# A change to a kernel

A Trainium2 kernel in raw Bass. Each change is traced through the code before it is run; then its result is given, and at the end why.

## The inputs

From the reference program:

~~~python
kernel_name = 'mk_cond_resid_d4_seqx_r2_8e56ab'
~~~

The reference program's inputs, by name, type and shape:

~~~text
x: float32 [2, 2048, 512]
cond_1024: float32 [2, 512]
L0_cond_W1: float32 [512, 512]
L0_cond_b1: float32 [512]
L0_cond_W2: float32 [512, 512]
L0_cond_b2: float32 [512]
L1_cond_Wx: float32 [512, 512]
L1_cond_Wh: float32 [512, 512]
L1_cond_b: float32 [512]
L2_cond_W_router: float32 [8, 1024]
L2_cond_router_bias: float32 [8]
L2_cond_s_w1: float32 [2, 1024, 512]
L2_cond_s_w3: float32 [2, 1024, 512]
L2_cond_s_w2: float32 [2, 512, 1024]
L2_cond_r_w1: float32 [8, 512, 512]
L2_cond_r_w2: float32 [8, 512, 512]
L3_cond_W: float32 [512, 1024]
L3_cond_b: float32 [512]
L3_cond_alpha: float32 [512]
~~~

## The kernel

This version passes the check below. Parts that the changes do not touch are left out, as marked.

~~~python
from contextlib import ExitStack
import numpy as np
import concourse.bass as bass
from concourse import mybir
ALU = mybir.AluOpType
ACT = mybir.ActivationFunctionType
AX = mybir.AxisListType
F32 = mybir.dt.float32
F32R = mybir.dt.float32r
F16 = mybir.dt.float16
I32 = mybir.dt.int32
P = 128
BATCH, TIME, D = 2, 2048, 512
KD = D // P
SEGS = 32
STEPS = TIME // SEGS
LANES = SEGS * BATCH
TOKENS = BATCH * TIME
CHUNK_STEPS = 4
CW = CHUNK_STEPS * LANES
CHUNKS = TOKENS // CW
TOL = 2.0 ** -19
EXPERTS = 8
GW = 512
# ... lines 25 to 29 left out
def scan_layer(nc, name, src, x_in, x_out, cond, ident, ones, warm, rough, leaky, parts, gate=None, ready=None):
    WARM, ROUGH = warm // CHUNK_STEPS, rough // CHUNK_STEPS
    PK = KD // parts
    own = [slice(h * PK, (h + 1) * PK) for h in range(parts)]
# ... lines 34 to 36 left out
    with ExitStack() as ctx:
        sb = lambda n, s, d=F32: ctx.enter_context(nc.sbuf_tensor(f"{name}_{n}", s, d))
        sems = []
        def sem(n):
            sems.append(nc.alloc_semaphore(name=f"{name}_{n}"))
            return sems[-1]
        psum = lambda n, s: ctx.enter_context(nc.psum_tensor(f"{name}_{n}", s, F32))
# ... lines 44 to 53 left out
            scale, inv_scale = sb("scale", [P, 1]), sb("inv_scale", [P, 1])
# ... lines 55 to 62 left out
        acc = [psum(f"acc{i}", [P, KD, CW]) for i in range(2)]
# ... lines 64 to 67 left out
        if gate:
# ... lines 69 to 79 left out
            inv, scl, fac = gate["inv"], gate["scl"], gate["fac"]
# ... lines 81 to 126 left out
        with nc.Block() as block:
# ... lines 128 to 182 left out
            def _(pe):
                def gate_rows(x, w):
                    for k in range(KD):
                        mm = nc.tensor.matmul(pg[0][0:BATCH, :], x[:, k, :], w[:, k, :], start=(k == 0), stop=(k == KD - 1))
                    mm.then_inc(row_mm, 1)
                def gate_turns():
                    for m in range(KD):
                        mm = nc.tensor.matmul(pg[1][:, BATCH * m:BATCH * m + BATCH], grow[:, m * P:(m + 1) * P], ident[0:BATCH, 0:BATCH], start=True, stop=True)
# ... lines 191 to 195 left out
                if gate:
# ... lines 197 to 208 left out
                    for k in range(KD):
                        mm = nc.tensor.matmul(pg[2][0:BATCH, 0:EXPERTS], cond[:, k, :], wrt[:, k, :], start=(k == 0), stop=(k == KD - 1))
# ... lines 211 to 218 left out
                def bulk(q, p, m, rough):
# ... lines 220 to 229 left out
                    cols = slice(m * P, (m + 1) * P)
                    for k in range(KD):
                        for w, x in (((wx_hi, x_hi),) if rough else ((wx_hi, x_hi), (wx_lo, x_hi), (wx_hi, x_lo))):
                            mm = nc.tensor.matmul(acc[p][:, m, :], w[:, k, cols], x[p][:, k, :],
                                                  start=(not gate and m % 2 == 0 and k == 0 and x is x_hi and w is wx_hi), stop=False, skip_group_check=True)
                    if not gate:
                        mm = nc.tensor.matmul(acc[p][:, m, :], b2[:, cols], ones16, start=False, stop=False, skip_group_check=True)
                    if m == KD - 1:
                        mm.then_inc(bulk_done, 1)
                def chunk(q, p, c, o, u, ahead):
                    rough = rough_chunk(q)
                    for j in range(CHUNK_STEPS):
# ... lines 242 to 244 left out
                        def state(ms, ks, w, h, last=False):
                            for m in range(*ms.indices(KD)):
                                for k in range(*ks.indices(KD)):
                                    mm = nc.tensor.matmul(out[m], w[:, k, m * P:(m + 1) * P], h[:, k, at:at + LANES], start=False,
# ... lines 249 to 298 left out
            def _(act):
# ... lines 300 to 335 left out
                def chunk(q, p, c, o, u, ahead):
                    for j in range(CHUNK_STEPS):
                        s = q * CHUNK_STEPS + j
                        cols = slice(j * LANES, (j + 1) * LANES)
# ... lines 340 to 380 left out
            def _(dve):
                done = [0]
                def link(ins):
                    done[0] += 1
                    ins.then_inc(w_chain, 1)
                    dve.wait_ge(w_chain, done[0])
# ... lines 387 to 471 left out
                def chunk(q, p, c, o, u, ahead):
                    for j in range(CHUNK_STEPS):
                        s = q * CHUNK_STEPS + j
                        at = 0 if is_first(c, j) else BATCH
                        cols = slice(j * LANES, (j + 1) * LANES)
# ... lines 477 to 495 left out
                        if o is not None:
                            if j == 0:
                                wait_alone(dve, stored[p], (u + 1) * 16, 16)
                            add = nc.vector.tensor_tensor(xo[p][:, :, cols], xs_chunk(c)[:, :, cols], hist[p][:, :, cols], ALU.add)
# ... lines 500 to 563 left out
HID = 16
# ... lines 565 to 570 left out
SLOT_TILES = (2 * TOKENS + EXPERTS * (P - 1)) // P
SLOTS = SLOT_TILES * P
TILES = TOKENS // P
GROUP_TILES = GW // P
NORMS_S, NORMS_R = 12, 16
PART_GROUPS = 4
ORDER = ((7, 0, 1, 2), (3, 4, 5, 6))
RETURNS = (1, 2, 0, 7)
EARLY = ((4, 8), (5, 9), (0, 10), (1, 10), (2, 11), (3, 11), (7, 12))
ROUGH_CHUNK, ROUGH_STEPS, ROUGH_AT = 2, 28, 35
# ... lines 581 to 585 left out
ROWS_RING = 4
# ... lines 587 to 590 left out
def row_ring(keep, t):
    half = t % ROWS_RING
# ... lines 593 to 621 left out
def shared_part(nc, src, part, keep, x_in, x_out, dram):
    first_part = part == 0
    arena, ident = keep["arena"], keep["ident"]
    inv, scl, fac = keep["inv"], keep["scl"], keep["fac"]
    gsel, slots = keep["gsel"], keep["slots"]
    group = ORDER[part]
    slot = lambda gl: (gl + part) % 2
    ITEMS = PART_GROUPS * HID
    hidden = (lambda i: (i + 1) % HID) if first_part else (lambda i: i)
    LOADED = HID if first_part else HID - 1
    load_tile = lambda q: hidden(q + HID - LOADED)
    with ExitStack() as ctx:
        sb = lambda n, s, d=F32: ctx.enter_context(nc.sbuf_tensor(f"sh{part}_{n}", s, d))
        sem = lambda n: ctx.enter_context(nc.semaphore(f"sh{part}_{n}"))
        psum = lambda n, s: ctx.enter_context(nc.psum_tensor(f"sh{part}_{n}", s, F32))
# ... lines 637 to 649 stand in the diff
            at[0] += 2 * words
            if dtype != F16:
                a = a.bitcast(dtype)
# ... lines 653 to 655 left out
        x_loaded = [sem("x_loaded0"), sem("x_loaded1")]
        xh_ready, xl_ready = sem("xh_ready"), sem("xl_ready")
        p1_filled, p1_free, sig_ready = sem("p1_filled"), sem("p1_free"), sem("sig_ready")
# ... lines 659 to 665 stand in the diff
            la_hi, la_lo = (scratch(KD * GW // 2, "p (k t) -> p k t", F16, k=KD) for _ in range(2))
            turned = scratch(GROUP_TILES * D, "p (j c) -> p j c", F16, j=GROUP_TILES)
            T3 = [P, TILES, EXPERTS]
# ... lines 669 to 690 left out
            at[0] = EBASE + 4 * KD * CW + 2 * KD * GW
            at_lane = [scratch(LISTED * P // 2, "p (i n) -> p i n", F16, i=LISTED) for _ in range(2)]
            in_tile = [scratch(LISTED * (SLOT_TILES + 1) // 2, "p (i n) -> p i n", F16, i=LISTED) for _ in range(2)]
            assert at[0] <= EBASE + 4 * KD * CW + 2 * KD * GW + 2 * GROUP_TILES * D
# ... lines 695 to 698 left out
            const_in, zeroed, list_ready, list_used, listed = sem("const_in"), sem("zeroed"), sem("list_ready"), sem("list_used"), sem("listed")
        else:
            xold = scratch(2 * KD * CW, "p (c k n) -> p c k n", c=2, k=KD)
# ... lines 702 to 712 stand in the diff
        CHOSEN = 13
        COUNTED = CHOSEN + 9
# ... lines 715 to 725 left out
        def split_at(j):
            last = matrix_end(order[j])
            return E_AT + j if last is None else (PART_GROUPS - 1) * HID + (last - 1) + 2
        def stage_load(q):
            if q < LOADED:
                return src["shared_w"][load_tile(q)], TILE
            q -= LOADED
# ... lines 733 to 735 left out
                return src["norms_r"][q].rearrange("p r n -> p (r n)"), MATRIX
            return src["routed_w"][order[q - NORMS_R]], MATRIX
        STAGES = LOADED + (NORMS_R + 2 * EXPERTS if first_part else 2)
# ... lines 739 to 747 stand in the diff
        tile_cols = lambda b, j: b[:, j // 2, :, (j % 2) * P:(j % 2) * P + P]
        with nc.Block() as block:
            @block.sync
            def _(sp):
# ... lines 752 to 757 left out
                    sp.dma_start(stage[q % 2][:, 0:words], what).then_inc(stage_in[q % 2], 16)
                def load_x(gl):
                    if gl >= 2:
# ... lines 761 to 768 stand in the diff
                    if a:
                        sp.wait_ge(la_lo_ready, KD * a)
                    if a == LOOKS - 1:
# ... lines 772 to 774 left out
                def turn_look(a, k):
                    if a and k == 0:
                        sp.wait_ge(xt_stored, 16 * a)
                    for half, (x, ready) in enumerate(((la_hi, la_hi_ready), (la_lo, la_lo_ready))):
                        sp.wait_ge(ready, KD * a + k + 1)
                        c = half * D + k * P
                        sp.dma_start_transpose(turned[:, :, c:c + P], x[:, k, :]).then_inc(row_turned, 16)
                def store_look(a):
                    sp.wait_ge(row_turned, 16 * 2 * KD * (a + 1))
                    sp.dma_start(dram["xt"][a * GW:(a + 1) * GW, :].rearrange("(j p) c -> p j c", p=P), turned).then_inc(xt_stored, 16)
                def load_old(gl):
                    if gl:
                        sp.wait_ge(old_out, 16 * gl)
                    sp.dma_start(xold, x_out[2 * RETURNS[gl]:2 * RETURNS[gl] + 2].rearrange("c p k n -> p c k n")).then_inc(old_in, 16)
                def finished(g):
# ... lines 790 to 792 left out
                    else:
                        sp.wait_ge(old_out, 16 * (RETURNS.index(g) + 1))
                def load_pair(v):
                    c, half = ROUGH_CHUNK + v // 2, v % 2
# ... lines 797 to 801 left out
                    sp.dma_start(scan["z"][v % 2], x_out[c][:, :, half * 2 * LANES:(half + 1) * 2 * LANES]).then_inc(z_in[v % 2], 16)
                def load_chunks(g):
                    sp.wait_ge(h_used, (PART_GROUPS - 1) * HID + (4 * (g + 1) * KD * CW - 1) // (2 * TILE) + 1)
# ... lines 805 to 811 stand in the diff
                    sp.dma_start(brow[:], src["l3_b"]).then_inc(b_in, 16)
                    sp.dma_start(decay[:], src["l3_alpha"]).then_inc(b_in, 16)
                if first_part:
# ... lines 815 to 818 left out
                for n in range(ITEMS):
                    gl, i = divmod(n, HID)
                    if n + LEAD + 1 < (LOADED if first_part else STAGES):
# ... lines 822 to 831 left out
                    if first_part:
# ... lines 833 to 838 left out
                        elif a is not None:
                            store_look(a)
                        if NORM_AT - AHEAD <= n < NORM_AT - AHEAD + NORMS_R:
                            load_stage(LOADED + n - (NORM_AT - AHEAD))
# ... lines 843 to 853 stand in the diff
                        v, second_step = divmod(n - (ROUGH_AT - 2), 2)
                        if 0 <= v < ROUGH_STEPS // 2 and not second_step:
                            load_pair(v)
                        for g, item in EARLY:
                            if n == (PART_GROUPS - 1) * HID + item:
                                load_chunks(g)
                if first_part:
                    sp.wait_ge(stored[0], 16 * (PART_GROUPS // 2))
# ... lines 862 to 865 left out
                else:
                    sp.wait_ge(old_out, 16 * PART_GROUPS)
            @block.tensor
            def _(pe):
                def first(n):
# ... lines 871 to 877 stand in the diff
                        u = 2 * n + half
                        if u >= P1:
                            pe.wait_ge(p1_free, u - P1 + 1)
                        if first_part and n == 0:
                            pe.wait_ge(lead_done, half + 1)
                        j = 0
                        for k in range(KD):
                            if first_part and u == 0:
                                pe.wait_ge(xl_ready, k + 1)
                            hi = w0 + half * PIECE + k * P
                            for w, x in ((hi, xh), (hi + TILE, xh), (hi, xl)):
                                mm = nc.tensor.matmul(p1[u % P1][:], arena[:, w:w + P], x[slot(gl)][:, :, k, :], start=(j == 0), stop=(j == 3 * KD - 1))
                                j += 1
                        mm.then_inc(p1_filled, 1)
                def second(n):
                    gl, i = divmod(n, HID)
# ... lines 894 to 896 left out
                    if i == 0 and gl:
                        pe.wait_ge(p2_free, KD * gl)
                    w0 = hidden(i) * 2 * TILE + 2 * PIECE
                    for m in range(KD):
                        hi = w0 + m * P
# ... lines 902 to 916 stand in the diff
                        pe.wait_ge(px_free, a)
                    else:
                        pe.wait_ge(wr_ready, 1)
                    for t in range(GROUP_TILES):
                        i = 0
                        for k in range(KD):
                            for x, w in ((la_hi, wr_hi), (la_hi, wr_lo), (la_lo, wr_hi)):
                                mm = nc.tensor.matmul(px[:, t * EXPERTS:(t + 1) * EXPERTS], x[:, k, t * P:(t + 1) * P], w[:, k, :],
                                                      start=(i == 0), stop=(i == 3 * KD - 1))
                                i += 1
                    mm.then_inc(px_filled, 1)
                def spread_max(links, w, turn):
                    pe.wait_ge(chain, links + 2 * turn)
                    if turn == 0:
                        mm = nc.tensor.matmul(px[0:w, 0:P], mxs[:, 0:w], ident[:], start=True, stop=True)
                    else:
                        mm = nc.tensor.matmul(px[:, P:P + w], full[0:w, :], diag[0:w, 0:w], start=True, stop=True)
                    mm.then_inc(hop, 1)
                def rough_step(s):
# ... lines 936 to 942 left out
                    for m in range(KD):
                        cols = slice(m * P, (m + 1) * P)
# ... lines 945 to 947 left out
                    for m in range(KD):
                        nc.tensor.matmul(acc[:, m, :], b2[:, m * P:(m + 1) * P], scan["ones16"][:, 0:LANES], start=False, stop=False, skip_group_check=True)
                    for m in range(KD):
                        for k in range(KD):
                            mm = nc.tensor.matmul(acc[:, m, :], scan["wr_hi"][:, k, m * P:(m + 1) * P], scan["h_hi"][:, k, BATCH:], start=False,
                                                  stop=(k == KD - 1), skip_group_check=True)
                    mm.then_inc(pre_ready, 1)
                if first_part:
                    pe.wait_ge(zeroed, 1)
                for n in range(ITEMS):
# ... lines 958 to 970 stand in the diff
                        pe.wait_ge(chain, 2)
                        nc.tensor.matmul(px[:, P:P + 1], keep["ones"][0:1, :], lk_mx[0:1, 1:2], start=True, stop=True).then_inc(hop, 1)
                    if first_part and n == ROUTE_AT + 2:
                        pe.wait_ge(chain, CHOSEN)
                        for h in range(2):
                            mm = nc.tensor.matmul(px[:, h * P:(h + 1) * P], both[:, h * 16:(h + 1) * 16, :].rearrange("p t e -> p (t e)"), full, start=True, stop=True)
                        mm.then_inc(hop, 1)
                    if first_part and n == ROUTE_AT + 4:
                        pe.wait_ge(chain, COUNTED)
                        for h in range(2):
                            nc.tensor.matmul(px[:, 0:264], counts[:, h, :], offset[:, h, :], start=(h == 0), stop=False)
                        nc.tensor.matmul(px[:, 0:256], upper, both.rearrange("p t e -> p (t e)"), start=False, stop=True).then_inc(hop, 1)
                    u = n - (ROUTE_AT + 8) - 1
                    if first_part and 0 <= u < LISTS:
                        pe.wait_ge(list_ready, u + 1)
                        for i in range(LISTED):
                            mm = nc.tensor.matmul(px[:, 0:SLOT_TILES], at_lane[u % 2][:, i, :], in_tile[u % 2][:, i, 0:SLOT_TILES],
                                                  start=(u == 0 and i == 0), stop=(u == LISTS - 1 and i == LISTED - 1))
                        mm.then_inc(list_used, 1)
                    if first_part and 1 <= n - SCALE_AT <= 2:
# ... lines 991 to 998 stand in the diff
                def split_tile(q):
                    if q >= LEAD:
# ... lines 1001 to 1003 left out
                    nc.scalar.activation(arena[:, w0:w0 + 2 * PIECE], raw[:, 0:2 * PIECE], ACT.Copy, scale=scl[:, 1:2])
                    nc.scalar.activation(arena[:, w0 + 2 * PIECE:w0 + TILE], raw[:, 2 * PIECE:TILE], ACT.Copy, scale=scl[:, 2:3]).then_inc(stage_hi, 1)
                def split_matrix(j):
                    q = LOADED + NORMS_R + j
                    act.wait_ge(stage_in[q % 2], in_stage(q))
                    if j == 0:
                        act.wait_ge(chain, ROUTED + 8)
                        act.wait_ge(xt_stored, 16 * LOOKS)
                    last = matrix_end(order[j])
                    if last is not None:
                        act.wait_ge(h_used, (PART_GROUPS - 1) * HID + last)
                    w0 = RBASE + order[j] * 2 * MATRIX
                    col = 4 + order[j] % 2
                    nc.scalar.activation(arena[:, w0:w0 + MATRIX], stage[q % 2][:], ACT.Copy, scale=scl[:, col:col + 1]).then_inc(stage_hi, 1)
# ... lines 1018 to 1047 left out
                for n in range(ITEMS):
# ... lines 1049 to 1056 left out
                    nc.scalar.copy(h_hi[n % 2][:], full_h[n % 2][:]).then_inc(hh_ready, 1)
                    if n + AHEAD < LOADED:
                        split_tile(n + AHEAD)
                    if first_part:
# ... lines 1061 to 1064 left out
                        elif a is not None:
# ... lines 1066 to 1069 left out
                    elif n == MAX_AT + 5:
                        act.wait_ge(stage_in[LOADED % 2], in_stage(LOADED))
                        act.wait_ge(chain, 6)
                        nc.scalar.activation(scan["wr_hi"][:], wr_raw, ACT.Copy, scale=lk_scale[:, 0:1]).then_inc(wr_hi_ready, 1)
# ... lines 1074 to 1085 stand in the diff
                        act.wait_ge(h_used, ITEMS - 4)
                        for k in range(KD):
                            nc.scalar.copy(scan["x_hi"][c % 2][:, k, :], scan["xs"][:, c, k, :]).then_inc(split_done, 1)
                if first_part:
                    for j in range(2 * EXPERTS):
                        if split_at(j) >= ITEMS:
# ... lines 1092 to 1095 left out
            def _(dve):
                done = [0]
                part_lead = 1 if first_part else 0
                def link(ins):
                    done[0] += 1
                    ins.then_inc(chain, 1)
                    dve.wait_ge(chain, done[0])
# ... lines 1103 to 1122 left out
                def split_x(gl, k):
                    dve.wait_ge(xh_ready, KD * (gl - part) + k + 1)
                    nc.vector.scalar_tensor_tensor(xl[slot(gl)][:, :, k, :], xres[slot(gl)][:, :, k, :], scl[:, 0:1], xh[slot(gl)][:, :, k, :],
                                                   ALU.mult, ALU.subtract).then_inc(xl_ready, 1)
# ... lines 1127 to 1132 left out
                def routed_scales(turn):
# ... lines 1134 to 1138 left out
                    elif turn == 1:
                        dve.wait_ge(hop, 3)
                        link(nc.vector.tensor_reduce(row[0:2, :], px[0:2, 0:P], AX.X, ALU.max))
                        link(nc.vector.tensor_scalar(diag[0:2, 0:2], ident[0:2, 0:2], row[0:2, 0:1], None, ALU.mult))
                    else:
                        dve.wait_ge(hop, 4)
# ... lines 1145 to 1151 stand in the diff
                def choose(turn):
                    one = (one1, one2)[turn]
                    link(nc.vector.tensor_reduce(top, sel, AX.X, ALU.max))
# ... lines 1155 to 1158 left out
                    if turn == 0:
                        link(nc.vector.scalar_tensor_tensor(sel, one1, -1e30, sel, ALU.mult, ALU.add))
# ... lines 1161 to 1188 left out
                def spots_of():
                    link(nc.vector.tensor_tensor(sel, place[:, 0:256].rearrange("p (t e) -> p t e", e=EXPERTS), every(base), ALU.add))
                    for c, one in enumerate((one1, one2)):
                        link(nc.vector.tensor_tensor(key, sel, one, ALU.mult))
                        link(nc.vector.tensor_reduce(spot_f[:, c, :], key, AX.X, ALU.add))
                    link(nc.vector.tensor_copy(slots[:], spot_f))
                def lanes_of():
                    link(nc.vector.tensor_single_scalar(part_i, slots[:], 127, ALU.bitwise_and))
                    link(nc.vector.tensor_copy(part_f, part_i))
                    link(nc.vector.tensor_tensor(whole_f, spot_f, part_f, ALU.subtract))
                def list_part(u):
                    if u >= 2:
                        dve.wait_ge(list_used, u - 1)
                    for i in range(LISTED):
                        c, t = divmod(u * LISTED + i, TILES)
# ... lines 1204 to 1216 stand in the diff
                                                   la_hi[:, k, :].rearrange("p (c n) -> p c n", c=2), ALU.mult, ALU.subtract).then_inc(la_lo_ready, 1)
                def scores(a):
                    dve.wait_ge(px_filled, a + 1)
                    nc.vector.scalar_tensor_tensor(s[:, GROUP_TILES * a:GROUP_TILES * (a + 1), :], px[:, 0:GROUP_TILES * EXPERTS].rearrange("p (t e) -> p t e", e=EXPERTS),
                                                   fac[:, 5:6], keep["lt"][:].unsqueeze(1).broadcast_to([P, GROUP_TILES, EXPERTS]), ALU.mult, ALU.add).then_inc(logits_out, 1)
# ... lines 1222 to 1228 stand in the diff
                    dve.wait_ge(h_used, HID * (gl + 1))
                    if first_part and gl == 0:
# ... lines 1231 to 1237 stand in the diff
                        dve.wait_ge(px_free, LOOKS)
                        dve.wait_ge(xt_stored, 16 * LOOKS)
                        dve.wait_ge(const_in, 32)
                        link(nc.vector.tensor_tensor(sel, s, every(bias), ALU.add))
                        choose(0)
                    elif step == 1:
                        choose(1)
                        link(nc.vector.tensor_tensor(both, one1, one2, ALU.add))
                    elif step == 2:
# ... lines 1247 to 1318 left out
                def rough_sum(s):
# ... lines 1320 to 1324 left out
                    nc.vector.tensor_tensor(scan["gz"], scan["gz"], scan["hd"][:, :, BATCH:], ALU.add).then_inc(arg_ready, 1)
# ... lines 1326 to 1329 left out
                if first_part:
# ... lines 1331 to 1335 left out
                    split_tile(1)
                    dve.wait_ge(wr_hi_ready, 1)
                    nc.vector.scalar_tensor_tensor(wr_lo[:], wrx[:], scl[:, 3:4], wr_hi[:], ALU.mult, ALU.subtract).then_inc(wr_ready, 1)
# ... lines 1339 to 1346 stand in the diff
                    dve.wait_ge(p1_filled, 2 * n + 1)
                    nc.vector.scalar_tensor_tensor(half_h[n % 2][:], sig[n % 2][:], 2.0 ** -41, p1[2 * n % P1][:], ALU.mult, ALU.mult).then_inc(p1_free, 1)
                    dve.wait_ge(p1_filled, 2 * n + 2)
                    dve.wait_ge(p1_free, 2 * n + 1)
                    nc.vector.tensor_tensor(full_h[n % 2][:], half_h[n % 2][:], p1[(2 * n + 1) % P1][:], ALU.mult).then_inc(p1_free, 1)
                    if 4 <= i < 4 + KD and gl + 1 < PART_GROUPS:
                        split_x(gl + 1, i - 4)
                    dve.wait_ge(hh_ready, n + 1)
                    nc.vector.tensor_tensor(h_lo[n % 2][:], full_h[n % 2][:], h_hi[n % 2][:], ALU.subtract).then_inc(h_ready, 1)
# ... lines 1356 to 1364 stand in the diff
                        split_tile(n + AHEAD)
                    if first_part:
# ... lines 1367 to 1370 left out
                        elif a is not None:
# ... lines 1372 to 1376 left out
                        if n == SCALE_AT:
                            dve.wait_ge(stage_done, LOADED + NORMS_R)
                        if 0 <= n - SCALE_AT <= 2:
                            routed_scales(n - SCALE_AT)
                        for j in range(2 * EXPERTS):
# ... lines 1382 to 1389 stand in the diff
                            rough_left(rough)
                        v, half = divmod(n - (ROUGH_AT - 2), 2)
                        if 0 <= v < ROUGH_STEPS // 2 and half:
                            for clip in (True, False):
                                rough_input(v, clip)
                if not first_part:
                    dve.wait_ge(h_used, ITEMS - 2)
# ... lines 1397 to 1405 left out
            def _(pool):
                if first_part:
# ... lines 1408 to 1412 left out
                    pool.wait_ge(p1_filled, 2 * (PART_GROUPS - 1) * HID)
# ... lines 1414 to 1416 left out
                else:
                    nc.gpsimd.memset(b2[:], 0.0).then_inc(b_zeroed, 1)
                    for i in range(2):
                        pool.wait_ge(keep["y_stored"][i], Y_STORED[i])
                    for number in range(8 * PART_GROUPS):
# ... lines 1422 to 1428 stand in the diff
def add_shared(nc, keep, part, slot):
    for m in range(KD):
        x = keep["xres"][slot][:, :, m, :]
        nc.vector.scalar_tensor_tensor(x, keep["p2"][m][:].rearrange("p (c n) -> p c n", c=2), keep["fac"][:, 1:2], x, ALU.mult, ALU.add
                                       ).then_inc(keep["p2_free"][part], 1)
def store_last(sp, keep, part, x_out):
    slot, c = (PART_GROUPS - 1 + part) % 2, 2 * ORDER[part][-1]
    sp.wait_ge(keep["p2_free"][part], KD * PART_GROUPS)
# ... lines 1437 to 1440 left out
def routed_part(nc, src, keep, x_in, x_out, dram):
    arena, ident16, fac = keep["arena"], keep["ident16"], keep["fac"]
# ... lines 1443 to 1447 left out
    with ExitStack() as ctx:
        sb = lambda n, s, d=F32: ctx.enter_context(nc.sbuf_tensor(f"ro_{n}", s, d))
        sem = lambda n: ctx.enter_context(nc.semaphore(f"ro_{n}"))
        psum = lambda n, s, d=F32: ctx.enter_context(nc.psum_tensor(f"ro_{n}", s, d))
# ... lines 1452 to 1456 left out
        pf, py = [psum(f"pf{i}", [P, D]) for i in range(2)], [psum(f"py{i}", [P, D]) for i in range(2)]
        rows_in = keep["rows_in"]
        stage_in, x_loaded, xh_ready, xl_ready = sem("stage_in"), sem("x_loaded"), sem("xh_ready"), sem("xl_ready")
        f_done, g_done, hh_ready, hs_ready, s_done, y_ready = (sem(n) for n in ("f_done", "g_done", "hh_ready", "hs_ready", "s_done", "y_ready"))
        xt_in, ht_in = keep["xt_in"], [sem("ht_in0"), sem("ht_in1")]
        stored = keep["y_stored"]
        with nc.Block() as block:
# ... lines 1464 to 1503 left out
            def _(pe):
                def product(out, a, e, w0):
                    i = 0
                    for k in range(KD):
                        for lhs, w in ((0, 0), (0, MATRIX), (D, 0)):
                            mm = nc.tensor.matmul(out, a[:, lhs + k * P:lhs + (k + 1) * P],
# ... lines 1510 to 1518 left out
                def second(t, e):
                    pe.wait_ge(ht_in[t % 2], 16 * (t // 2 + 1))
                    if t >= 2:
                        pe.wait_ge(y_ready, t - 1)
                    product(py[t % 2][:], ht[t % 2], e, 2 * MATRIX).then_inc(s_done, 1)
# ... lines 1524 to 1532 left out
            def _(act):
                def leave(t):
# ... lines 1535 to 1541 stand in the diff
                        act.wait_ge(hs_ready, t - 1)
                    nc.scalar.activation(h[t % 2], pf[t % 2][:], ACT.Gelu, scale=fac[:, 2:3]).then_inc(g_done, 1)
                    act.wait_ge(g_done, t + 1)
                    if t >= 2:
                        act.wait_ge(ht_in[t % 2], 16 * (t // 2))
                    nc.scalar.activation(hs[t % 2][:, 0:D], h[t % 2], ACT.Copy, scale=fac[:, 3:4]).then_inc(hh_ready, 1)
                    if t >= LAG:
                        leave(t - LAG)
                    if SPLIT_AT <= t < SPLIT_AT + KD:
                        act.wait_ge(x_loaded, 16)
                        nc.scalar.activation(xh[:, :, t - SPLIT_AT, :], xres[:, :, t - SPLIT_AT, :], ACT.Copy, scale=scl[:, 0:1]).then_inc(xh_ready, 1)
# ... lines 1553 to 1565 left out
def build(nc, src, out, x2, x3, dram):
    with ExitStack() as ctx:
        sb = lambda n, s, d=F32: ctx.enter_context(nc.sbuf_tensor(n, s, d))
        ident, ones, ident16 = sb("ident", [P, P]), sb("ones", [4, P]), sb("ident16", [P, P], F16)
        cond, lt, wrx = sb("cond", [P, KD, BATCH]), sb("lt", [P, EXPERTS]), sb("wrx", [P, KD, EXPERTS])
        sums = sb("sums", [P, NORMS_S + NORMS_R, KD])
        inv, scl, fac = sb("inv", [P, 6]), sb("scl", [P, 6]), sb("fac", [P, 6])
# ... lines 1573 to 1578 left out
        sem = lambda n: ctx.enter_context(nc.semaphore(n))
        pair = lambda n, d: [sm(f"{n}{i}", [P, 2, KD, CW], d) for i in range(2)]
        base = nc.sbuf_base
        keep = {**kept, "spent": spent, "x2_stored": x2_stored, "cond": cond, "ident": ident, "ones": ones, "arena": sm("arena", [P, ARENA], F16),
# ... lines 1583 to 1587 left out
                "p2": [ctx.enter_context(nc.psum_tensor(f"p2_{i}", [P, GW], F32)) for i in range(KD)], "p2_free": [sem(f"p2_free{i}") for i in range(2)],
# ... lines 1589 to 1622 left out
    before = each(np.less.outer(e, e).T)
# ... lines 1624 to 1659 left out
~~~

## The check

Each version is built for the chip and then run in the instruction-level simulator with its race detector on. The run must end, and the outputs must be finite and agree with the reference within bounds. A version can fail by a data race, a semaphore race, a deadlock, NaN or inf, wrong values, a read of memory that it has not written, or a refusal by the build. The simulator fills memory that was never written with NaN and refuses most reads of bytes that still belong to an earlier tile.

## Change 1, to the kernel above

~~~diff
--- before.py
+++ after.py
@@ -637,13 +637,13 @@
         stage, xres, xh, xl = (keep[n] for n in ("stage", "xres", "xh", "xl"))
         sig = [sb(f"sig{i}", [P, GW]) for i in range(2)]
         half_h = [sb(f"half_h{i}", [P, GW]) for i in range(2)]
-        full_h = [sb(f"full_h{i}", [P, GW]) for i in range(2)]
+        full_h = half_h
         h_hi = [sb(f"h_hi{i}", [P, GW], F16) for i in range(2)]
         h_lo = [sb(f"h_lo{i}", [P, GW], F16) for i in range(2)]
-        P1 = 3 if first_part else 2
+        P1 = 3
         p1 = [psum(f"p1_{i}", [P, GW]) for i in range(P1)]
         p2 = keep["p2"]
-        px = psum("px", [P, GW])
+        px = psum("px" if first_part else "acc", [P, GW])
         at = [EBASE]
         def scratch(words, dims=None, dtype=F32, **sizes):
             a = arena[:, at[0]:at[0] + 2 * words]
@@ -659,7 +659,8 @@
         hh_ready, h_ready, h_used = sem("hh_ready"), sem("h_ready"), sem("h_used")
         p2_free = keep["p2_free"][part]
         stored, STORED = keep["stored"], 0 if first_part else 16 * (PART_GROUPS // 2)
-        px_filled, px_free = sem("px_filled"), sem("px_free")
+        if first_part:
+            px_filled, px_free = sem("px_filled"), sem("px_free")
         chain, hop = sem("chain"), sem("hop")
         if first_part:
             la = scratch(2 * KD * CW, "p (c k n) -> p c k n", c=2, k=KD)
@@ -702,11 +703,13 @@
             ya, yb = [scratch(D) for _ in range(2)], [scratch(D) for _ in range(2)]
             y_in = [sem("y_in0"), sem("y_in1")]
             y_part, y_ready, old_in, old_out = sem("y_part"), sem("y_ready"), sem("old_in"), sem("old_out")
+            pair_hi, pair_ready, y_turned, y_half, y_added = (sem(n) for n in ("pair_hi", "pair_ready", "y_turned", "y_half", "y_added"))
             scan, cond = keep["scan"], keep["cond"]
             brow, b_lo, b2, decay, lk_scale, lk_mx = (keep[n] for n in ("brow", "b_lo", "b2", "decay", "lk_scale", "lk_mx"))
             wr_raw, wx_raw = (stage[q % 2][:].rearrange("p (k n) -> p k n", k=KD) for q in (LOADED, LOADED + 1))
             b_in, b_zeroed, wr_hi_ready, wx_hi_ready, b_lo_ready, split_done = (sem(n) for n in ("b_in", "b_zeroed", "wr_hi_ready", "wx_hi_ready", "b_lo_ready", "split_done"))
-            acc = psum("acc", [P, KD, LANES])
+            acc = px[:, 0:KD * LANES].rearrange("p (k n) -> p k n", k=KD)
+            pair16, turned = sb("pair16", [P, 2 * D], F16), sb("turned", [P, 2 * D], F16)
             z_in, rough_room, x16_ready = [sem("z_in0"), sem("z_in1")], sem("rough_room"), sem("x16_ready")
             pre_ready, g_ready, gz_ready, arg_ready, hi_ready, hd_ready = (
                 sem(n) for n in ("pre_ready", "g_ready", "gz_ready", "arg_ready", "hi_ready", "hd_ready"))
@@ -739,9 +742,13 @@
         in_stage = lambda q: 16 * ((q - LEAD) // 2 + 1) if q >= LEAD else 0
         MAX_AT = HID + GROUP_TILES * 2 + 1
         SCALE_STEPS = (0, 2, 4, 6, 7, 8, 9)
-        def jobs(n):
+        def returned(n):
             gl, i = divmod(n, HID)
-            return [(8 * gl + i - 1, gl, "own" if i > GROUP_TILES else "old", (i - 1) % GROUP_TILES)] if 1 <= i <= 8 else ()
+            step = 1 if gl == PART_GROUPS - 1 else 2
+            j, rest = divmod(i - 1, step)
+            if not 0 <= n < ITEMS or rest or not 0 <= j < 2 * GROUP_TILES:
+                return None
+            return 2 * GROUP_TILES * gl + j, gl, "own" if j >= GROUP_TILES else "old", j % GROUP_TILES
         def look(n):
             a, i = divmod(n - look_at(0), 3)
             return (a, i) if 0 <= a < LOOKS else (None, None)
@@ -761,8 +768,15 @@
                         sp.wait_ge(stored[slot(gl)], STORED + 16 * (gl // 2))
                     c = 2 * group[gl]
                     sp.dma_start(xres[slot(gl)][:], x_in[c:c + 2].rearrange("c p k n -> p c k n")).then_inc(x_loaded[slot(gl)], 16)
+                def turn_rows(number):
+                    if number:
+                        sp.wait_ge(y_added, number)
+                    sp.wait_ge(pair_ready, number + 1)
+                    sp.dma_start_transpose(turned[:].rearrange("p (q n) -> p q n", n=P), pair16[:]).then_inc(y_turned, 16)
                 def store_x(gl):
                     sp.wait_ge(p2_free, KD * (gl + 1))
+                    if not first_part:
+                        sp.wait_ge(y_added, 2 * GROUP_TILES * (gl + 1))
                     c = 2 * group[gl]
                     sp.dma_start(x_out[c:c + 2].rearrange("c p k n -> p c k n"), xres[slot(gl)][:]).then_inc(stored[slot(gl)], 16)
                 def load_look(a):
@@ -805,7 +819,7 @@
                     finished(g)
                     sp.dma_start(scan["xs"][:, 2 * g:2 * g + 2], x_out[2 * g:2 * g + 2].rearrange("c p k n -> p c k n")).then_inc(keep["lk_loaded"][g], 16)
                 def store_old(gl):
-                    sp.wait_ge(px_free, 8 * gl + GROUP_TILES)
+                    sp.wait_ge(y_added, 2 * GROUP_TILES * gl + GROUP_TILES)
                     sp.dma_start(x_out[2 * RETURNS[gl]:2 * RETURNS[gl] + 2].rearrange("c p k n -> p c k n"), xold).then_inc(old_out, 16)
                 if not first_part:
                     load_old(0)
@@ -843,11 +857,13 @@
                         for j in range(2 * EXPERTS):
                             if n == min(split_at(j) - 2, ITEMS - 1):
                                 load_stage(LOADED + NORMS_R + j)
-                    elif i == 6:
+                    elif i == 9:
                         store_old(gl)
                         if gl + 1 < PART_GROUPS:
                             load_old(gl + 1)
                     if not first_part:
+                        if returned(n):
+                            turn_rows(returned(n)[0])
                         if n == MAX_AT + 6:
                             sp.wait_ge(b_lo_ready, 1)
                             sp.dma_start(b2[1:2, :], b_lo[:]).then_inc(b_in, 16)
@@ -871,7 +887,7 @@
                     gl, i = divmod(n, HID)
                     if i == 0 and gl:
                         pe.wait_ge(xl_ready, KD * (gl + 1 - part))
-                    if gl == 0 and n + LOADED > HID:
+                    if gl == 0 and n and n + LOADED >= HID:
                         pe.wait_ge(stage_done, n + LOADED - HID + 1)
                     w0 = hidden(i) * 2 * TILE
                     for half in range(2):
@@ -902,15 +918,6 @@
                         for j, (w, h) in enumerate(((hi, h_hi), (hi + TILE, h_hi), (hi, h_lo))):
                             mm = nc.tensor.matmul(p2[m][:], arena[:, w:w + P], h[n % 2][:], start=(i == 0 and j == 0), stop=(i == HID - 1 and j == 2))
                     mm.then_inc(h_used, 1)
-                def job(number, a, kind, j):
-                    if number:
-                        pe.wait_ge(px_free, number)
-                    if not first_part and number == 2 * 8:
-                        pe.wait_ge(chain, 3)
-                    pe.wait_ge(y_ready, number + 1)
-                    for k in range(KD):
-                        mm = nc.tensor.transpose(px[:, k * P:(k + 1) * P], yb[number % 2][:, k * P:(k + 1) * P], ident[:])
-                    mm.then_inc(px_filled, 1)
                 def logits(a):
                     pe.wait_ge(la_lo_ready, KD * (a + 1))
                     if a:
@@ -958,13 +965,9 @@
                     first(n)
                     if not first_part and 0 <= n - ROUGH_AT < ROUGH_STEPS:
                         rough_step(n - ROUGH_AT)
-                    todo = () if first_part else jobs(n)
-                    if todo:
-                        job(*todo[0])
                     if first_part and look(n)[1] == 2:
                         logits(look(n)[0])
                     if not first_part and n == MAX_AT + 2:
-                        pe.wait_ge(px_free, 16)
                         pe.wait_ge(chain, 1)
                         nc.tensor.matmul(px[0:1, 0:P], lk_mx[:, 0:1], ident[:], start=True, stop=True).then_inc(hop, 1)
                     if not first_part and n == MAX_AT + 4:
@@ -991,8 +994,6 @@
                         spread_max(ROUTED + 2, 2, n - SCALE_AT - 1)
                     if n:
                         second(n - 1)
-                    if len(todo) > 1:
-                        job(*todo[1])
                 second(ITEMS - 1)
             @block.scalar
             def _(act):
@@ -1074,12 +1075,23 @@
                     elif n == MAX_AT + 6:
                         act.wait_ge(stage_in[(LOADED + 1) % 2], in_stage(LOADED + 1))
                         nc.scalar.activation(scan["wx_hi"][:], wx_raw, ACT.Copy, scale=lk_scale[:, 0:1]).then_inc(wx_hi_ready, 1)
+                    if not first_part and returned(n):
+                        number = returned(n)[0]
+                        act.wait_ge(y_ready, number + 1)
+                        if number:
+                            act.wait_ge(y_turned, 16 * number)
+                        nc.scalar.copy(pair16[:, 0:D], yb[number % 2]).then_inc(pair_hi, 1)
                     if not first_part and 0 <= n - ROUGH_AT < ROUGH_STEPS:
                         step = n - ROUGH_AT
                         act.wait_ge(pre_ready, step + 1)
                         nc.scalar.activation(scan["gt"], acc[:], ACT.Sigmoid, scale=keep["lk_inv"][:, 0:1]).then_inc(g_ready, 1)
                         act.wait_ge(arg_ready, step + 1)
                         nc.scalar.activation(scan["h_hi"][:, :, BATCH:], scan["gz"], ACT.Tanh).then_inc(hi_ready, 1)
+                    if not first_part and returned(n + 1):
+                        number, a, kind, j = returned(n + 1)
+                        t = (group[a] if kind == "own" else RETURNS[a]) * GROUP_TILES + j
+                        act.wait_ge(y_in[number % 2], 32 * (number // 2 + 1))
+                        nc.scalar.activation(ya[number % 2], ya[number % 2], ACT.Copy, scale=gsel[:, 0, t:t + 1]).then_inc(y_part, 1)
                     if not first_part and n >= ITEMS - 2:
                         c = ROUGH_CHUNK + ROUGH_STEPS // CHUNK_STEPS + n - (ITEMS - 2)
                         act.wait_ge(keep["lk_loaded"][c // 2], 16)
@@ -1145,7 +1157,7 @@
                         scales(4, 2)
                         link(nc.vector.tensor_tensor(fac[:, 2:3], inv[:, 0:1], inv[:, 4:5], ALU.mult))
                         link(nc.vector.scalar_tensor_tensor(fac[:, 3:4], scl[:, 0:1], 2.0 ** -13, scl[:, 4:5], ALU.mult, ALU.mult))
-                        link(nc.vector.scalar_tensor_tensor(fac[:, 4:5], fac[:, 2:3], 2.0 ** 13, inv[:, 5:6], ALU.mult, ALU.mult))
+                        link(nc.vector.scalar_tensor_tensor(fac[:, 4:5], fac[:, 2:3], 2.0 ** 25, inv[:, 5:6], ALU.mult, ALU.mult))
                 if first_part:
                     wide = lambda a: a.unsqueeze(2).broadcast_to(T3)
                     every = lambda a: a.unsqueeze(1).broadcast_to(T3)
@@ -1204,13 +1216,22 @@
                         nc.vector.tensor_scalar(at_lane[u % 2][:, i, :], lanes, part_f[:, c, t:t + 1], token[:, t:t + 1], ALU.is_equal, ALU.mult)
                         one = nc.vector.tensor_scalar(in_tile[u % 2][:, i, 0:SLOT_TILES], starts, whole_f[:, c, t:t + 1], None, ALU.is_equal)
                     one.then_inc(list_ready, 1)
-                def job(number, a, kind, j):
+                def add_rows(number, a, kind, j):
                     dst = xres[slot(a)] if kind == "own" else xold
                     if kind == "old" and j == 0:
                         dve.wait_ge(old_in, 16 * (a + 1))
-                    dve.wait_ge(px_filled, number + 1)
+                    if a:
+                        dve.wait_ge(p2_free, KD * a)
+                    dve.wait_ge(y_turned, 16 * (number + 1))
                     cols = tile_cols(dst, j)
-                    nc.vector.tensor_tensor(cols, cols, px[:].rearrange("p (k n) -> p k n", k=KD), ALU.add).then_inc(px_free, 1)
+                    for half, signal in enumerate((y_half, y_added)):
+                        part_t = turned[:, half * D:(half + 1) * D].rearrange("p (k n) -> p k n", k=KD)
+                        nc.vector.scalar_tensor_tensor(cols, part_t, fac[:, 4:5], cols, ALU.mult, ALU.add).then_inc(signal, 1)
+                        if half == 0:
+                            dve.wait_ge(y_half, number + 1)
+                def low_rows(number):
+                    dve.wait_ge(pair_hi, number + 1)
+                    nc.vector.tensor_tensor(pair16[:, D:2 * D], yb[number % 2], pair16[:, 0:D], ALU.subtract).then_inc(pair_ready, 1)
                 def split_look(a, k):
                     dve.wait_ge(la_hi_ready, KD * a + k + 1)
                     nc.vector.scalar_tensor_tensor(la_lo[:, k, :].rearrange("p (c n) -> p c n", c=2), la[:, :, k, :], scl[:, 0:1],
@@ -1222,7 +1243,6 @@
                 def weigh(number, a, kind, j):
                     t = (group[a] if kind == "own" else RETURNS[a]) * GROUP_TILES + j
                     dve.wait_ge(y_in[number % 2], 32 * (number // 2 + 1))
-                    nc.vector.tensor_scalar(ya[number % 2], ya[number % 2], gsel[:, 0, t:t + 1], None, ALU.mult).then_inc(y_part, 1)
                     dve.wait_ge(y_part, number + 1)
                     nc.vector.scalar_tensor_tensor(yb[number % 2], yb[number % 2], gsel[:, 1, t:t + 1], ya[number % 2], ALU.mult, ALU.add).then_inc(y_ready, 1)
                 def leave(gl):
@@ -1231,7 +1251,7 @@
                         for s_in in keep["x2_stored"]:
                             dve.wait_ge(s_in, X2_STORED)
                     if not first_part:
-                        dve.wait_ge(px_free, 8 * (gl + 1))
+                        dve.wait_ge(y_added, 2 * GROUP_TILES * (gl + 1))
                     add_shared(nc, keep, part, slot(gl))
                 def route(step):
                     if step == 0:
@@ -1339,8 +1359,6 @@
                 else:
                     for q in range(LEAD):
                         split_tile(q)
-                if not first_part:
-                    weigh(*jobs(1)[0])
                 for n in range(ITEMS):
                     gl, i = divmod(n, HID)
                     dve.wait_ge(sig_ready, n + 1)
@@ -1356,9 +1374,10 @@
                     rough = n - ROUGH_AT if not first_part and 0 <= n - ROUGH_AT < ROUGH_STEPS else None
                     if rough is not None:
                         rough_sum(rough)
-                    if not first_part:
-                        for todo in jobs(n):
-                            job(*todo)
+                    if not first_part and returned(n):
+                        low_rows(returned(n)[0])
+                    if not first_part and returned(n - 1):
+                        add_rows(*returned(n - 1))
                     if i == 0 and gl:
                         leave(gl - 1)
                     if n + AHEAD < LOADED:
@@ -1382,8 +1401,8 @@
                             if n == split_at(j):
                                 split_matrix(j)
                     else:
-                        for ahead in (jobs(n + 1) if n + 1 < ITEMS and n else ()):
-                            weigh(*ahead)
+                        if returned(n + 1):
+                            weigh(*returned(n + 1))
                         if n - MAX_AT in SCALE_STEPS:
                             scan_scale(SCALE_STEPS.index(n - MAX_AT))
                         if rough is not None:
@@ -1422,7 +1441,7 @@
                         gl, i = divmod(number, 8)
                         t = (group[gl] if i >= GROUP_TILES else RETURNS[gl]) * GROUP_TILES + i % GROUP_TILES
                         if number >= 2:
-                            pool.wait_ge(px_filled, number - 1)
+                            pool.wait_ge(pair_ready, number - 1)
                         for c, y in enumerate((ya, yb)):
                             nc.gpsimd.indirect_dma_start(y[number % 2], None, dram["y"], bass.IndirectOffsetOnAxis(ap=slots[:, c, t:t + 1], axis=0)
                                                          ).then_inc(y_in[number % 2], 16)
@@ -1535,7 +1554,7 @@
                     act.wait_ge(s_done, t + 1)
                     if t >= 2:
                         act.wait_ge(stored[t % 2], 16 * (t // 2))
-                    nc.scalar.activation(y[t % 2], py[t % 2][:], ACT.Copy, scale=fac[:, 4:5]).then_inc(y_ready, 1)
+                    nc.scalar.activation(y[t % 2], py[t % 2][:], ACT.Copy, scale=2.0 ** -12).then_inc(y_ready, 1)
                 for t in range(SLOT_TILES):
                     act.wait_ge(f_done, t + 1)
                     if t >= 2:
~~~

### Trace

1. Hunks in order.
   - `full_h = half_h`, `P1 = 3`, and `px` renamed "acc" in part 1: SBUF and PSUM banks.
   - `px_filled`/`px_free` exist only in the first part.
   - Part 1 gets five semaphores, `acc` as a view of `px`, and `pair16` and `turned`.
   - `returned(n)` replaces `jobs(n)`.
   - SP gets `turn_rows`, an extra wait in `store_x`, and `store_old` at i == 9 on `y_added`.
   - PE: the `first` wait changes; `job` and its waits go.
   - ACT: fp16 high copy of `yb`, scaling of `ya`.
   - `fac[:,4]` uses 2^25 and the routed store uses 2^-12.
   - DVE: `add_rows`, `low_rows`, shorter `weigh`, `leave` on `y_added`, prologue `weigh` removed.
   - Pool waits on `pair_ready`.

2. Space. Part 1 drops two [128,512] fp32 tiles, 4096 bytes per partition, and adds two [128,1024] fp16 tiles, 4096 bytes: net zero. The first part only shrinks. PSUM in part 1: `p1` 3 + `p2` 4 + `px` 1 = 8 banks; before it was 2+4+1+1 = 8. `acc` needs KD*LANES = 256 columns of the 512. Closed.

3. Does the aliased `full_h` race? `half_h[n%2]` is written with `.then_inc(p1_free, 1)`, and `dve.wait_ge(p1_free, 2 * n + 1)` precedes the in-place multiply, so the read of completed data holds. ACT's `h_hi` copy reads it; DVE at n waits `hh_ready, n + 1`, and the next write to that slot is at n+2. `h_lo` reads it earlier on DVE, and the next item's `dve.wait_ge(p1_free, 2 * n + 1)` counts an increment issued after that read, before the slot is rewritten; the old `full_h` was covered the same way. Closed.

4. `P1 = 3`: u = 0,1,2 start without a `p1_free` wait; u = 3 waits 1; u = 127 waits 125. DVE frees in u order and indexes `% P1`. With three banks, n = 1 (u = 2) is no longer held by `p1_free`. Are its weights ready? In part 1 LOADED = 15 and `load_tile(0)` = 1. The new condition at n = 1 is 1+15 >= 16, waiting `stage_done` 1, which is tile q = 0. n = 15 waits 15. In the first part, n = 1 waits 2 as before and n = 0 is excluded as before. That change closes the gap.

5. `px` sharing in part 1. PE writes px[0,0:128] at n = 27 after chain 1, and column 128 at n = 29 after chain 2. The removed `wait_ge(chain, 3)` once ordered later writes behind DVE's read. Can `rough_step(0)` at n = 35 overwrite column 128 first? It reads `scan["wr_hi"]`, which ACT writes after `act.wait_ge(chain, 6)`. The wait for that operand stands in omitted lines 936-942, but the data dependency existed before. The transposes into `px` are gone, so dropping `px_free, 16` loses nothing. The start flag of `acc` is in omitted lines; the bank is otherwise idle by then.

6. `returned(n)`. For gl 0..2 step 2: i = 0 gives divmod(-1,2) = (-1,1), None; i = 1,3,...,15 give j = 0..7. For gl = 3: i = 0 gives j = -1, None; i = 1..8 give 0..7. Numbers run 0..31 once each, and -1 and 64 give None. Pool's kind rule (`i >= GROUP_TILES` is own) matches.

7. First trip. Pool gathers 0 and 1. ACT at n = 0 waits `y_in[0]` 32, scales `ya[0]`, `y_part` = 1. DVE at n = 0 weighs, `y_ready` = 1. ACT n = 1 copies to `pair16[:,0:D]`, `pair_hi` = 1. DVE n = 1 writes the low half, `pair_ready` = 1. SP n = 1 transposes, `y_turned` = 16. DVE n = 2 adds both halves with a `y_half` wait between; `y_added` = 1. For number 1, ACT waits `y_turned` 16 before rewriting `pair16`; SP waits `y_added` 1 before rewriting `turned`. Pool's number 2 waits `pair_ready` 1, after both readers of `yb[0]` and the reader of `ya[0]`.

8. Dense stretch: gl = 3, n = 50, number 25. ACT waits `y_turned` 400: transpose 24, issued by SP at n = 49 after `y_added` 24, supplied by `add_rows(23)` earlier. DVE n = 50 does `low_rows(25)`, then `add_rows(24)`, making `y_added` 25; SP n = 50 then issues transpose 25. No cycle. Last: number 31 at n = 56, added at n = 57. Only one transpose is in flight, so `y_turned` counts cannot mix two DMAs.

9. Can SP, now tied to DVE and ACT, starve stage loads? ACT's `split_tile(n + AHEAD)` precedes `pair_hi` of n. DVE's prologue splits `range(LEAD)`, so continuity needs AHEAD = LEAD; that tile is loaded by SP at iteration n-1. No cycle. Rough steps: ACT's pair copy stands before the `pre_ready`/`arg_ready` waits, while `rough_sum` on DVE precedes `low_rows`; the sigmoid and tanh of n need nothing from `low_rows(n)`. DVE's `weigh` needs `y_part` from ACT after tanh, which needs `arg_ready`, already issued. Closed.

10. SP at n = 31 waits `b_lo_ready` after `turn_rows(15)`. If DVE raised it only at n = 34, `add_rows(16)` would stall behind transpose 16. The raising line is omitted. SP used to wait there at the same n; chain 6 is complete by n = 30, so an early step is plausible, but no printed line proves it.

11. `store_old` at i = 9 waits 8gl+4; j = 3 is added at i = 8 (gl < 3) or i = 5 (gl = 3). `load_old(gl+1)` follows and `add_rows` waits `old_in`. Rereads: chunk pair g = 7 is loaded at n = 60, after `store_old(3)` at n = 57. g = 0 at n = 58 follows the store at 41. `store_x` waits on `y_added` 8(gl+1), and DVE adds number 8gl+7 at i = 0 before `leave(gl)`. `add_rows`' `p2_free` wait KD*a is met by `leave(a - 1)`, at i = 0 of group a.

12. Layout. `turn_look` uses out[p,j,c] from in[c, j*128+p] with four blocks; here eight blocks, q = 0..3 high and 4..7 low. Slicing at half*D as (k n) gives channel block k by token, matching `tile_cols`. The Trainium skill's DMA page asks for HWDGE, a 2-byte dtype, a partition count that is a multiple of 16, and an SBUF destination: all met. It also warns about transposing streams in flight together; only SP transposes in this block, and Pool's gather is plain.

13. Scale. y was py·fac2·2^13·inv5. Now y = py·2^-12 and fac4 = fac2·2^25·inv5; the product is equal. fp16 range: `hs` uses the analogous 2^-13 to fit its fp16 tile; 2^-12 on py is looser by one bit, with gates weighting it. The bounds are in omitted scale code. The high plus low pair keeps about 22 bits. `fac` lives in `keep`, written before part 1.

14. Forecast. No certain fault found. The riskiest new access is ACT's rewrite of `pair16` under a running transpose, closed by `act.wait_ge(y_turned, 16 * number)`. Residual risk: SP stalling on `b_lo_ready`, fp16 overflow, and omitted rough-step waits. A pass is expected.

Verdict before the run: it passes the check (chance of passing: 81 in 100).

### Result

The version passed the check. It also gave the right result on a Trainium2 chip.

## Why change 1 passed

A near version failed with a data race:

~~~text
RaceCondition: Single-core race (core 0)
READ(arena) without proper synchronization with prior op WRITE(arena) which is Activation instruction #746, but this READ is only synchronized with Activation instructions through #745.
Prior Instruction I-26464 : ACT Activation out=[dt.float16@arena_set+3072:[[69632, 128], [1, 1024]]] in=[dt.float32@stage0_set:[[2048, 128], [1, 1024]], 0, dt.float32@scl_set+1:[[6, 128], [1, 1]], 0] func=ActivationFunctionType.Copy 
[cut]
~~~

From that version to this one:

~~~diff
--- before.py
+++ after.py
@@ -888,5 +888,5 @@
                     if i == 0 and gl:
                         pe.wait_ge(xl_ready, KD * (gl + 1 - part))
-                    if gl == 0 and n + LOADED > HID:
+                    if gl == 0 and n and n + LOADED >= HID:
                         pe.wait_ge(stage_done, n + LOADED - HID + 1)
                     w0 = hidden(i) * 2 * TILE
~~~

The place most easily broken is the first read of tile 1's weights in part 1. `P1 = 3` lets u = 0, 1 and 2 run without `p1_free`. With two banks, u = 2 waited for `p1_free` 1. DVE raises that only after its prologue `split_tile(q)` for `range(LEAD)`, so the wait likely also covered the staged tile. That was likely the passing kernel's protection.

LOADED is 15 in part 1, so `load_tile(0)` is `hidden(0 + 16 - 15)`, which is tile 1. The old test `n + LOADED > HID` gives 16 > 16 at n = 1 and skips `stage_done`. The new `n + LOADED >= HID` makes PE wait for `stage_done` 1.

The near version has the old test. Its message names the write at `arena_set+3072`, 1024 wide. That is `2 * TILE` for tile 1, with TILE = 1536 and `2 * PIECE` = 1024, the first activation of ACT's split. PE was ordered only through Activation #745, and the write is #746. The printed part does not name the reader; it is likely the u = 2 matmul. The rule, from the message and the code, is that PE must wait on a signal implying ACT's write. The `stage_done` increment is in left-out lines.

The trace in hindsight. The forecast was right, and step 4 decided it: n = 1 now waits for `stage_done` 1.

Step 11, "DVE adds number 8gl+7 at i = 0 before leave(gl)", is false for gl = 3: number 31 is added at n = 57, i = 9. No `leave(3)` is called: the last call is `leave(2)`, at n = 48.

Step 13, "`hs` uses the analogous 2^-13", leaves out two factors: its scale is `fac[:, 3:4]`, which is `scl[:, 0:1]` times 2^-13 times `scl[:, 4:5]`. "Looser by one bit" does not follow.

Steps 5, 9, 10 and 13 rested partly on left-out lines. The pass settles their doubts on the rough-step waits, the stage loads, `b_lo_ready` and fp16 range, for the tested inputs.

To carry over. When a change adds a buffer to a ring, find what the dropped early wait on the ring's release also ordered, such as the first weights staged in the prologue, and check that a wait of their own covers the first trips.
